# A change to a kernel

A Trainium2 kernel in raw Bass. Each change is traced through the code before it is run; then its result is given, and at the end why.

## The inputs

From the reference program:

~~~python
kernel_name = 'mk_conv_seq_d4_conv_nchw1024_r4_b827c9'
~~~

The reference program's inputs, by name, type and shape:

~~~text
x: float32 [1, 256, 32, 32]
L0_conv_mask: float32 [1, 4, 8, 8]
L0_conv_w1: float32 [64, 64, 1, 1]
L0_conv_w2: float32 [64, 16, 3, 3]
L0_conv_w3: float32 [256, 16, 1, 1]
L1_conv_w1: float32 [64, 256, 1, 1]
L1_conv_gn1_scale: float32 [64]
L1_conv_gn1_bias: float32 [64]
L1_conv_w_off: float32 [27, 64, 3, 3]
L1_conv_b_off: float32 [27]
L1_conv_w2: float32 [64, 64, 3, 3]
L1_conv_gn2_scale: float32 [64]
L1_conv_gn2_bias: float32 [64]
L1_conv_w3: float32 [256, 64, 1, 1]
L1_conv_gn3_scale: float32 [256]
L1_conv_gn3_bias: float32 [256]
L2_conv_w1: float32 [64, 256, 1, 1]
L2_conv_b1: float32 [64]
L2_conv_w_off: float32 [18, 64, 3, 3]
L2_conv_b_off: float32 [18]
L2_conv_w2: float32 [64, 64, 3, 3]
L2_conv_b2: float32 [64]
L2_conv_w3: float32 [256, 64, 1, 1]
L2_conv_b3: float32 [256]
L3_conv_theta_w: float32 [16, 256]
L3_conv_theta_b: float32 [16]
L3_conv_phi_w: float32 [16, 256]
L3_conv_phi_b: float32 [16]
L3_conv_g_w: float32 [16, 256]
L3_conv_g_b: float32 [16]
L3_conv_w_w: float32 [256, 16]
L3_conv_w_b: float32 [256]
L3_conv_bn_gamma: float32 [256]
L3_conv_bn_beta: float32 [256]
~~~

## The kernel

This version passes the check below. Parts that the changes do not touch are left out, as marked.

~~~python
from contextlib import ExitStack
import concourse.bass as bass
from concourse import mybir
F32 = mybir.dt.float32
F32R = mybir.dt.float32r
I32 = mybir.dt.int32
ALU = mybir.AluOpType
ACT = mybir.ActivationFunctionType
P = 128
C = 256
CT = C // P
H = W = 32
N = H * W
HALF = N // 2
TILES = N // P
ROWS = P // W
HID = 64
TAPS = 9
DENSE = 2
GTAPS = TAPS - DENSE
PAIRS = GTAPS // 2
CHUNKS = DENSE * TILES
PARTS = [(0, 4), (4, GTAPS)]
UNITS = len(PARTS) * TILES
IDLE = [13, 6, 14, 8, 12, 8, 10, 2, 6, 2, 4, 2, 3, 3, 1, 1]
LAG = 2
BESIDE = [0, 0, 1, 1, 2, 1, 1, 2, 1, 1, 2, 1, 1, 2, 0, 0]
RESIDUAL = [1, 0, 1, 2]
AHEAD = 2
FIRST_TAP_ENDS = [sum(BESIDE[:u + 1]) >= TILES for u in range(UNITS)].index(True)
PREPARE = [(-1, -1, -1), (3, FIRST_TAP_ENDS - AHEAD, 5)]
HRING = 3
SRING = 4
CORNERS = 4
PATCH = CORNERS * HID
PW = W + 2
GROUPS0 = 4
G0 = HID // GROUPS0
D = 16
EPS = 1e-5
MAGIC = 1.5 * 2.0 ** 23
SLOT = 32
RUN = N // P
RING = 5
TPAD = H
FIRST = [("w1c", CT * G0), ("w1m", CT * GROUPS0), ("mask", 64), ("w2c", TAPS * G0),
         ("w2m", GROUPS0), ("w3c", HID), ("w3m", GROUPS0), ("ident", P)]
SECOND = [("g2", P), ("g8", P), ("base", 3 * TILES * TAPS), ("dbase", 3 * CHUNKS), ("sel", 3 * DENSE), ("ramp", W + P),
          ("b1w1", CT * HID), ("b1off", TAPS * 27), ("b1boff", 27), ("b1w2", (PAIRS + 1) * HID), ("b1wd", DENSE * HID), ("b1w3", C),
          ("gn1s", 1), ("gn1b", 1), ("gn2s", 1), ("gn2b", 1), ("gn3s", CT), ("gn3b", CT),
          ("b2w1", CT * HID), ("b2off", TAPS * 18), ("b2boff", 18), ("b2w2", (PAIRS + 1) * HID), ("b2wd", DENSE * HID), ("b2w3", C),
          ("b2b1", 1), ("b2b2", 1), ("b2b3", CT),
          ("tpgw", CT * 4 * D), ("pgb", 2 * D), ("thb", 1), ("www", C),
          ("bns", CT), ("bnb", CT)]
B_C1 = 0
B_OM = 2
B_ST = [2, 3]
B_SMALL = 3
B_OFF = 4
B_V = 0
B_D = [4, 5]
B_Y = 6
B_C3 = 4
def width(fields):
    return sum(n for _, n in fields)
def conv_chain(nc, x_in, first_in, second_in, wb_in, out):
    with ExitStack() as ctx:
        def sb(name, shape, dt=F32):
            return ctx.enter_context(nc.sbuf_tensor(name, shape, dt))
        def sem(name):
            return ctx.enter_context(nc.semaphore(name))
# ... lines 72 to 79 left out
        for tile, fields in ((first, FIRST), (second, SECOND)):
            at = 0
            for name, n in fields:
                fld[name] = tile[:, at:at + n]
                at += n
        ident = fld["ident"]
        mask_x = sb("mask_x", [HID, 8, W])
        mask = sb("mask", [P, N])
        w1bd = sb("w1bd", [P, CT, GROUPS0, G0])
        w2s = sb("w2s", [P, TAPS, 2, HID], F32R)
        w3bd = sb("w3bd", [HID, GROUPS0, HID])
        feat = sb("feat", [HID, N + RUN])
        split = sb("split", [P, PW, PW], F32R)
        offw = [sb(f"offw{b}", [P, TAPS, 4, SLOT], F32R) for b in range(2)]
        om_sb = sb("om_sb", [2 * SLOT, N])
        om_split = sb("om_split", [P, N], F32R)
        m0 = sb("m0", [P, N])
        hid = 3 * [sb("hid", [HID, N])]
        feat_t = sb("feat_t", [P, RUN + 1, HID])
        bias_pos = [sb(f"bias_pos{b}", [P, 3, TILES, TAPS]) for b in range(2)]
        pos = sb("pos", [P, 3, TILES * TAPS])
        low = sb("low", [P, 2, TILES * TAPS])
        row_y = sb("row_y", [P, TILES * TAPS])
        dist = sb("dist", [P, 2, TILES * TAPS])
        absd = sb("absd", [P, 2, 2, TILES * TAPS])
        hat = sb("hat", [P, 2, 2, TILES * TAPS])
        sig = sb("sig", [P, TILES * TAPS])
        corner_w = sb("corner_w", [P, TILES * TAPS * CORNERS])
        hat_m = sb("hat_m", [P, 2, TILES * TAPS])
        idx = [sb(f"idx{b}", [P, TILES * TAPS], I32) for b in range(2)]
        G = sb("G", [P, RING, GTAPS, PATCH])
        GW = sb("GW", [P, CORNERS, GTAPS, HID])
        GA = sb("GA", [P, 2, GTAPS, HID])
        GS = sb("GS", [P, 2, GTAPS, HID])
# ... lines 114 to 116 left out
        V = sb("V", [P, TILES, DENSE, HID])
# ... lines 118 to 125 left out
        S_own = sb("S", [P, N])
        S = [S_own[:], x0[:, 0, :], x0[:, 1, :], mask[:]]
        sT = sb("sT", [P, 2, PAIRS + 1, P])
        st = sb("st", [P, CT, 2, 6])
        mv = sb("mv", [P, CT, 2])
        gm = sb("gm", [P, CT, 2])
        var = sb("var", [P, CT])
        rstd = sb("rstd", [P, CT])
        sc = sb("sc", [P, CT])
        nb = sb("nb", [P, CT])
        zeros = sb("zeros", [P, P])
        warm = sb("warm", [TPAD, 1])
        half_neg = sb("half_neg", [P, CT])
        pgT = feat[0:2 * D]
        pg = sb("pg", [P, TILES, 2 * D])
        th = sb("th", [2 * D, N])
        mt = sb("mt", [D, D])
        at_w = sb("at_w", [D + 1, C])
        ps = ctx.enter_context(nc.psum_tensor("ps", [P, 8, 512], F32))
        table = [nc.dram_tensor(f"table{b}", (TPAD + N, PATCH), F32, kind="Internal").ap()
                 for b in range(2)]
        s_first, s_second, s_wb = sem("s_first"), sem("s_second"), sem("s_wb")
        s_x = [sem(f"s_x{t}") for t in range(CT)]
        s_zero = sem("s_zero")
        s_const = sem("s_const")
        s_wbd = sem("s_wbd")
        s_masked = sem("s_masked")
        s_low = sem("s_low")
        s_d = sem("s_d")
# ... lines 155 to 172 left out
        s_sb = sem("s_sb")
        s_tr = sem("s_tr")
        s_om = sem("s_om")
        s_ftA, s_ftD = sem("s_ftA"), sem("s_ftD")
        s_tab = [sem(f"s_tab{b}") for b in range(2)]
        s_pos, s_idx, s_dist, s_abs = sem("s_pos"), sem("s_idx"), sem("s_dist"), sem("s_abs")
        s_hat, s_sig, s_w4 = sem("s_hat"), sem("s_sig"), sem("s_w4")
        s_gather = [[[sem(f"s_gather{b}_{t}_{part}") for part in range(len(PARTS))]
                     for t in range(TILES)] for b in range(2)]
        s_gw = sem("s_gw")
# ... lines 183 to 207 left out
        block = ctx.enter_context(nc.Block())
        def half(ap, h):
            return ap[:, h * HALF:(h + 1) * HALF]
        def half_rows(h):
            return slice(1 + h * H // 2, 1 + (h + 1) * H // 2)
        def as_rows(ap):
            return ap.rearrange("p (y x) -> p y x", x=W)
        def quarter(m, h):
            return ps[:, B_C3 + 2 * m + h, :]
        def chunks_at(u):
            return range(sum(BESIDE[:u]), sum(BESIDE[:u + 1]))
        def prepared_at(u, b):
            return [(i, axis) for i in range(DENSE) for axis in range(3 - b)
                    if PREPARE[i][axis] == u]
        QUARTERS = [(h, m) for h in range(2) for m in range(CT)]
        LAST_QUARTERS = [(0, 1), (0, 0), (1, 0), (1, 1)]
        order = [(b, i, axis, h) for b in range(2) for i in range(DENSE)
                 for axis in range(0, 3 - b, 2) for h in range(2)]
        def turn(*which):
            return order.index(which) % len(B_D), order.index(which) // len(B_D)
        def table_view(tab, row, side):
            return tab[row:row + N, side * P:(side + 1) * P].rearrange("(p j) e -> p j e", j=RUN)
        def table_source():
            ap = feat_t[:, 0:RUN, :]
            return bass.AP(ap.tensor, ap.offset, [list(ap.ap[0]), [HID, RUN], [1, 2 * HID]])
        @block.sync
        def _(sp):
            sp.dma_start(first[:], first_in).then_inc(s_first, 16)
            sp.dma_start(x0[:, 1, :], x_in[1]).then_inc(s_x[1], 16)
            sp.dma_start(second[:], second_in).then_inc(s_second, 16)
            sp.dma_start(at_w[D:D + 1, :], wb_in).then_inc(s_wb, 16)
            sp.wait_ge(s_zero, 1)
            for b in range(2):
                sp.dma_start(table[b][0:TPAD, 0:P], zeros[0:TPAD]).then_inc(s_tab[b], 16)
                sp.dma_start(table[b][N:N + TPAD, P:PATCH], zeros[0:TPAD]).then_inc(s_tab[b], 16)
            for b in range(2):
                sp.wait_ge(s_ftA, b + 1)
                sp.wait_ge(s_ftD, b + 1)
                sp.dma_start(table_view(table[b], TPAD, 0), table_source()).then_inc(s_tab[b], 16)
            for h, m in QUARTERS:
                sp.wait_ge(s_yo[m], h + 1)
                sp.dma_start(half(out[m], h), half(yo[:, m, :], h)).then_inc(s_out, 16)
            sp.wait_ge(s_out, 16 * len(QUARTERS))
        @block.gpsimd
        def _(pool):
            pool.memset(zeros[:], 0.0).then_inc(s_zero, 1)
            pool.memset(split[:].bitcast(F32), 0.0).then_inc(s_const, 1)
            for b in range(2):
                pool.memset(offw[b][:].bitcast(F32), 0.0).then_inc(s_const, 1)
            pool.memset(feat[:, N:], 0.0).then_inc(s_const, 1)
            pool.memset(half_neg[:], -0.5).then_inc(s_const, 1)
            pool.memset(th[:], 1.0).then_inc(s_const, 1)
            def power(norm, p, m):
                pool.wait_ge(s_var, norm)
                pool.tensor_tensor(rstd[0:p, 0:m], var[0:p, 0:m], half_neg[0:p, 0:m],
                                   ALU.pow).then_inc(s_pow, 1)
            def gathers(b):
                pool.wait_ge(s_tab[b], 64)
                for t in range(TILES):
                    done = b * TILES + t
                    if t % (TILES // 2) == 0:
                        pool.wait_ge(s_idx, 2 * b + t // (TILES // 2) + 1)
                    if done >= RING:
                        pool.wait_ge(s_gw, len(PARTS) * (done - RING + 1))
                    for k in range(GTAPS):
                        n = t * TAPS + k
                        pool.indirect_dma_start(
                            out=G[:, done % RING, k, :], out_offset=None, in_=table[b],
                            in_offset=bass.IndirectOffsetOnAxis(ap=idx[b][:, n:n + 1], axis=0),
                        ).then_inc(s_gather[b][t][int(k >= PARTS[1][0])], 16)
            power(1, HID, 1)
            gathers(0)
            power(2, HID, 1)
            power(3, P, CT)
            gathers(1)
            power(4, P, CT)
        @block.vector
        def _(dve):
            steps = [0]
            bias_steps = [0]
            def then(ins):
                steps[0] += 1
                ins.then_inc(s_d, 1)
                dve.wait_ge(s_d, steps[0])
            def channel_stats(norm, p, m):
                for i in range(m):
                    then(dve.bn_aggr(mv[0:p, i, :], st[0:p, i, :, :].rearrange("p a b -> p (a b)")))
                for i in range(m):
                    ins = dve.scalar_tensor_tensor(out=mv[0:p, i, 1:2], in0=mv[0:p, i, 0:1],
                                                   scalar=mv[0:p, i, 0:1], in1=mv[0:p, i, 1:2],
                                                   op0=ALU.mult, op1=ALU.add)
                    ins.then_inc(s_mv, 1) if i == m - 1 else then(ins)
            def scale_bias(norm, p, m, mean, gamma, beta):
                then(dve.tensor_scalar(nb[0:p, 0:m], mean, -1.0, None, ALU.mult))
                dve.wait_ge(s_pow, norm)
                then(dve.tensor_tensor(sc[0:p, 0:m], rstd[0:p, 0:m], gamma, ALU.mult))
                for i in range(m):
                    dve.scalar_tensor_tensor(out=nb[0:p, i:i + 1], in0=nb[0:p, i:i + 1],
                                             scalar=sc[0:p, i:i + 1], in1=beta[:, i:i + 1],
                                             op0=ALU.mult, op1=ALU.add).then_inc(s_sb, 1)
                bias_steps[0] += m
                dve.wait_ge(s_sb, bias_steps[0])
            def group_norm(norm, p, m, gamma, beta):
                dve.wait_ge(s_gm, norm)
                then(dve.tensor_copy(gm[0:p, 0:m, :],
                                     ps[0:p, B_OM, 0:2 * m].rearrange("p (m s) -> p m s", s=2)))
                for i in range(m):
                    then(dve.scalar_tensor_tensor(out=var[0:p, i:i + 1], in0=gm[0:p, i, 0:1],
                                                  scalar=gm[0:p, i, 0:1], in1=gm[0:p, i, 1:2],
                                                  op0=ALU.mult, op1=ALU.subtract))
                dve.tensor_scalar(var[0:p, 0:m], var[0:p, 0:m], -1.0, EPS, ALU.mult,
                                  ALU.add).then_inc(s_var, 1)
                scale_bias(norm, p, m, gm[0:p, 0:m, 0], gamma, beta)
# ... lines 321 to 357 left out
            dve.tensor_copy(sel[:].rearrange("p d a q -> p (d a) q"),
                            fld["sel"][:, :, None].to_broadcast([P, 3 * DENSE, P])).then_inc(s_sel, 1)
            dve.tensor_copy(ramp[:], fld["ramp"][0:1, :]).then_inc(s_sel, 1)
            dbase = fld["dbase"].rearrange("p (a d t) -> p a d t", a=3, d=DENSE)
            def offset_operands(b):
                bo = fld[f"b{b + 1}boff"].rearrange("p (a k) -> p a k", k=TAPS)
                dve.tensor_tensor(dbias[b][:, 0:3 - b], dbase[:, 0:3 - b],
                                  bo[:, 0:3 - b, GTAPS:, None].to_broadcast([P, 3 - b, DENSE, TILES]),
                                  ALU.add).then_inc(s_dbias, 1)
                n = (3 - b) * TAPS
                for a in range(3 - b):
                    dve.tensor_tensor(bias_pos[b][:, a], base[:, a],
                                      bo[:, a, None, :].to_broadcast([P, TILES, TAPS]),
                                      ALU.add).then_inc(s_bpos, 1)
                w = fld[f"b{b + 1}off"].rearrange("p (t o) -> p t o", o=n)
                then(dve.tensor_copy(offw[b][:, :, 0, 0:n], w))
                dve.tensor_tensor(offw[b][:, :, 1, 0:n], w, offw[b][:, :, 0, 0:n].bitcast(F32),
                                  ALU.subtract).then_inc(s_offw, 1)
            offset_operands(0)
            for h in range(2):
                dve.wait_ge(s_low, h + 1)
                then(dve.tensor_tensor(half(m0[0:HID], h), ps[0:HID, B_OM + h, :],
                                       half(m0[0:HID], h), ALU.add))
                dve.scalar_tensor_tensor(out=half(hid[0], h), in0=half(m0[0:HID], h), scalar=0.0,
                                         in1=half(mask[0:HID], h), op0=ALU.max,
                                         op1=ALU.mult).then_inc(s_hid[0], 1)
            for q, (h, m) in enumerate(QUARTERS):
                if m:
                    dve.wait_ge(s_c3[0], q + 1)
                    dve.tensor_scalar(half(x1[:, m, :], h), quarter(m, h), 0.0, None,
                                      ALU.max).then_inc(s_xd[0], 1)
            offset_operands(1)
            def split_image(b):
                for h in range(2):
                    rows = slice(1 + h * H // 2, 1 + (h + 1) * H // 2)
                    src = as_rows(half(feat, h))
                    dve.wait_ge(s_pad[b], h + 1)
                    hi = split[0:HID, rows, 1:1 + W]
                    dve.tensor_copy(hi, src).then_inc(s_hi[b], 1)
                    dve.wait_ge(s_hi[b], h + 1)
                    dve.tensor_tensor(split[HID:P, rows, 1:1 + W], src, hi.bitcast(F32),
                                      ALU.subtract).then_inc(s_lo[b], 1)
            def sampling(b):
                axes = 3 - b
                dve.wait_ge(s_tr, b + 1)
                dve.tensor_copy(feat_t[:, RUN, :], ps[:, B_C1 + 1, 0:HID]).then_inc(s_ftD, 1)
                if b:
                    dve.wait_ge(s_w4, 1)
                if not b:
                    dve.wait_ge(s_bpos, 5)
                for h in range(2):
                    om = (ps[:, B_OM + h, 0:TILES * SLOT]
                          .rearrange("p (t s o) -> p t s o", s=2, o=SLOT))
                    tiles = slice(h * TILES // 2, (h + 1) * TILES // 2)
                    n = slice(h * TILES // 2 * TAPS, (h + 1) * TILES // 2 * TAPS)
                    dve.wait_ge(s_om, 2 * b + h + 1)
                    out_pos = pos[:, 0:axes, n].rearrange("p a (t k) -> p t a k", k=TAPS)
                    for part, other in enumerate((bias_pos[b][:, 0:axes, tiles]
                                                  .rearrange("p a t k -> p t a k"), out_pos)):
                        dve.tensor_tensor(
                            out_pos,
                            om[:, :, part, 0:axes * TAPS].rearrange("p t (a k) -> p t a k", k=TAPS),
                            other, ALU.add).then_inc(s_pos, 1)
                        dve.wait_ge(s_pos, 4 * b + 2 * h + part + 1)
                    then(dve.tensor_scalar(low[:, :, n], pos[:, 0:2, n], -0.5, 0.0, ALU.add, ALU.max))
                    then(dve.tensor_scalar(low[:, :, n], low[:, :, n], MAGIC, MAGIC + W - 2,
                                           ALU.add, ALU.min))
                    then(dve.tensor_scalar(row_y[:, n], low[:, 1, n], MAGIC - TPAD // W, float(W),
                                           ALU.subtract, ALU.mult))
                    dve.scalar_tensor_tensor(out=idx[b][:, n], in0=low[:, 0, n], scalar=MAGIC,
                                             in1=row_y[:, n], op0=ALU.subtract,
                                             op1=ALU.add).then_inc(s_idx, 1)
                for h in range(2):
                    dve.wait_ge(s_omhi, 2 * b + h + 1)
                    dve.tensor_tensor(half(om_split[2 * SLOT:], h), half(om_sb, h),
                                      half(om_split[0:2 * SLOT], h).bitcast(F32),
                                      ALU.subtract).then_inc(s_omlo, 1)
                dve.scalar_tensor_tensor(out=dist[:], in0=low[:], scalar=MAGIC, in1=pos[:, 0:2],
                                         op0=ALU.subtract, op1=ALU.subtract).then_inc(s_dist, 1)
                dve.wait_ge(s_hat, b + 1)
                hy = hat[:, :, 1, :]
                if b == 0:
                    dve.wait_ge(s_sig, 1)
                    then(dve.tensor_tensor(hat_m[:], hat[:, :, 1, :],
                                           sig[:, None, :].to_broadcast([P, 2, TILES * TAPS]), ALU.mult))
                    hy = hat_m[:]
                w4 = corner_w[:].rearrange("p (n y x) -> p n y x", x=2, y=2)
                hx = hat[:, :, 0, :]
                dve.tensor_tensor(
                    w4, hx.rearrange("p r n -> p n r")[:, :, None, :].to_broadcast([P, TILES * TAPS, 2, 2]),
                    hy.rearrange("p r n -> p n r")[:, :, :, None].to_broadcast([P, TILES * TAPS, 2, 2]),
                    ALU.mult).then_inc(s_w4, 1)
                dve.wait_ge(s_w4, b + 1)
            def modulate(i):
                dve.wait_ge(s_hx, i + 1)
                for h in range(2):
                    n, count = turn(0, i, 2, h)
                    dve.wait_ge(s_free[n], count + 1)
                dve.tensor_tensor(hat_x[:, i], hat_x[:, i], mod_x[:], ALU.mult).then_inc(s_hxm, 1)
                dve.wait_ge(s_hxm, i + 1)
            def hidden_stats(h):
                dve.wait_ge(s_c2[1], h + 1)
                then(dve.bn_stats(st[0:HID, 0, h, :], ps[0:HID, B_C1 + h, :]))
            def weigh(b):
                for h in range(2):
# ... lines 463 to 465 left out
                def product(c):
                    cd = b * CHUNKS + c
                    if c % TILES == 0:
                        if b == 0:
                            modulate(c // TILES)
                        else:
                            dve.wait_ge(s_hx, DENSE + c // TILES + 1)
                    dve.wait_ge(s_hy, cd + 1)
                    if cd >= SRING:
                        dve.wait_ge(s_dense, cd - SRING + 1)
                    dve.tensor_tensor(S[cd % SRING], hat_y[cd % HRING], hat_x[:, c // TILES],
                                      ALU.mult).then_inc(s_S, 1)
                for u in range(UNITS):
                    if u == UNITS - 1 and not b:
                        hidden_stats(0)
                    chunks = list(chunks_at(u + 1))
                    t, part = divmod(u, len(PARTS))
                    k0, k1 = PARTS[part]
                    done = b * UNITS + u
                    w = corner_w[:, (t * TAPS + k0) * CORNERS:(t * TAPS + k1) * CORNERS]
                    dve.wait_ge(s_gather[b][t][part], 16 * (k1 - k0))
                    if done >= 2:
                        dve.wait_ge(s_gs, done - 1)
                    dve.tensor_tensor(
                        GW[:, :, k0:k1].rearrange("p c k e -> p k c e"),
                        G[:, (b * TILES + t) % RING, k0:k1].rearrange("p k (c e) -> p k c e", e=HID),
                        w.rearrange("p (k c) -> p k c", c=CORNERS)[:, :, :, None]
                        .to_broadcast([P, k1 - k0, CORNERS, HID]), ALU.mult).then_inc(s_gw, 1)
                    if chunks:
                        product(chunks.pop(0))
# ... lines 496 to 533 left out
            for h in range(2):
                dve.wait_ge(s_pgm, h + 1)
                tiles = slice(h * TILES // 2, (h + 1) * TILES // 2)
                dve.tensor_tensor(pg[:, tiles], ps[:, B_OM + h, 0:TILES * D]
                                  .rearrange("p (t e) -> p t e", e=2 * D),
                                  fld["pgb"][:, None, :].to_broadcast([P, TILES // 2, 2 * D]),
                                  ALU.add).then_inc(s_pg, 1)
            dve.wait_ge(s_mtm, 1)
            dve.tensor_scalar(mt[:], ps[0:D, B_SMALL, 0:D], 1.0 / N, None, ALU.mult).then_inc(s_mt, 1)
            dve.wait_ge(s_atm, 1)
            dve.tensor_copy(at_w[0:D, :], ps[0:D, B_SMALL, 0:C]).then_inc(s_at, 1)
            for q, (h, m) in enumerate(QUARTERS):
                dve.wait_ge(s_wy, q + 1)
                then(dve.bn_stats(st[:, m, h, :], quarter(m, h)))
            for m in range(CT):
                then(dve.bn_aggr(mv[:, m, :], st[:, m, :, :].rearrange("p a b -> p (a b)")))
            dve.tensor_scalar(var[:], mv[:, :, 1], EPS, None, ALU.add).then_inc(s_var, 1)
            scale_bias(4, P, CT, mv[:, :, 0], fld["bns"], fld["bnb"])
            for h in range(2):
                dve.scalar_tensor_tensor(out=half(yo[:, 1, :], h), in0=quarter(1, h),
                                         scalar=sc[:, 1:2], in1=half(x3[:, 1, :], h),
                                         op0=ALU.mult, op1=ALU.add).then_inc(s_finD, 1)
                dve.wait_ge(s_finA, h + 1)
                dve.tensor_tensor(half(yo[:, 0, :], h), half(yo[:, 0, :], h), half(x3[:, 0, :], h),
                                  ALU.add).then_inc(s_yo[0], 1)
        @block.scalar
        def _(act):
            act.dma_start(x0[:, 0, :], x_in[0]).then_inc(s_x[0], 16)
            act.wait_ge(s_zero, 1)
            act.activation(warm[:], zeros[0:TPAD, 0:1], ACT.Sigmoid)
            act.wait_ge(s_const, 1)
            for h in range(2):
                act.wait_ge(s_masked, h + 1)
                act.activation(split[0:HID, half_rows(h), 1:1 + W], as_rows(half(m0[0:HID], h)),
                               ACT.Copy).then_inc(s_hi[0], 1)
            for h in range(2):
                act.wait_ge(s_c2[0], h + 1)
                act.activation(half(m0[0:HID], h), ps[HID:P, B_OM + h, :], ACT.Copy).then_inc(s_low, 1)
            for q, (h, m) in enumerate(QUARTERS):
                if not m:
                    act.wait_ge(s_c3[0], q + 1)
                    act.activation(half(x1[:, m, :], h), quarter(m, h), ACT.Relu).then_inc(s_xa[0], 1)
            def features(b, scale, bias):
                for h in range(2):
                    act.wait_ge(s_c1[b], h + 1)
                    act.activation(half(feat, h), ps[0:HID, B_C1 + h, :], ACT.Relu,
                                   scale=scale, bias=bias).then_inc(s_pad[b], 1)
            def sampling(b):
                act.wait_ge(s_tr, b + 1)
                act.activation(feat_t[:, 0:RUN, :], ps[:, B_C1, :].rearrange("p (j e) -> p j e", e=HID),
                               ACT.Copy).then_inc(s_ftA, 1)
                act.wait_ge(s_ftA, b + 1)
                act.wait_ge(s_ftD, b + 1)
                act.dma_start(table_view(table[b], 0, 1), table_source()).then_inc(s_tab[b], 16)
                for h in range(2):
                    act.wait_ge(s_omc, 2 * b + h + 1)
                    act.activation(half(om_sb, h), ps[0:2 * SLOT, B_OFF + h, :],
                                   ACT.Copy).then_inc(s_omA, 1)
                for h in range(2):
                    act.wait_ge(s_omA, 2 * b + h + 1)
                    act.activation(half(om_split[0:2 * SLOT], h), half(om_sb, h),
                                   ACT.Copy).then_inc(s_omhi, 1)
                if b == 0:
                    act.wait_ge(s_pos, 4)
                    act.activation(sig[:], pos[:, 2], ACT.Sigmoid).then_inc(s_sig, 1)
                act.wait_ge(s_dist, b + 1)
                for r in range(2):
                    act.activation(absd[:, r], dist[:], ACT.Abs, bias=float(r)).then_inc(s_abs, 1)
                act.wait_ge(s_abs, 2 * b + 2)
                act.activation(hat[:], absd[:], ACT.Relu, scale=-1.0, bias=1.0).then_inc(s_hat, 1)
# ... lines 604 to 618 left out
            def prepare_modulation(b, i):
                if i:
                    act.wait_ge(s_hxm, i)
                for h in range(2):
                    n, count = turn(b, i, 2, h)
                    act.wait_ge(s_full[n], count + 1)
                    act.activation(half(mod_x, h), ps[:, B_D[n], :], ACT.Sigmoid,
                                   bias=dbias[b][:, 2, i, 0:1]).then_inc(s_free[n], 1)
            def prepare(b, u):
                for i, axis in prepared_at(u, b):
                    if axis == 0:
                        prepare_x(b, i)
                    if axis == 2:
                        prepare_modulation(b, i)
# ... lines 633 to 645 left out
            def hidden(h):
                act.wait_ge(s_c2[2], h + 1)
                act.activation(half(hid[2], h), ps[0:HID, B_C1 + h, :], ACT.Relu,
                               bias=fld["b2b2"][0:HID]).then_inc(s_hid[2], 1)
            def result(h):
                act.wait_ge(s_c3[2], LAST_QUARTERS.index((h, 0)) + 1)
                act.activation(half(x3[:, 0, :], h), quarter(0, h), ACT.Relu,
                               bias=fld["b2b3"][:, 0:1]).then_inc(s_xa[2], 1)
            def phi_g(h):
                act.wait_ge(s_tpg, h + 1)
                act.activation(half(pgT, h), ps[2 * D:4 * D, B_C1 + h, :], ACT.Copy).then_inc(s_pgT, 1)
            def samples(b):
                act.wait_ge(s_dbias, 2)
# ... lines 659 to 677 left out
            for q, (h, m) in enumerate(QUARTERS):
                act.wait_ge(s_t[1], q + 1)
                act.activation(half(x2[:, m, :], h), half(x2[:, m, :], h), ACT.Relu,
                               bias=nb[:, m:m + 1]).then_inc(s_xd[1] if m else s_xa[1], 1)
            features(2, 1.0, fld["b2b1"][0:HID])
            sampling(1)
# ... lines 684 to 689 left out
            for h in range(2):
                act.activation(half(th[0:D], h), ps[0:D, B_C1 + h, :], ACT.Identity,
                               bias=fld["thb"][0:D]).then_inc(s_th, 1)
            act.wait_ge(s_sb, 1 + 1 + CT + CT)
            for h in range(2):
# ... lines 695 to 697 left out
                act.activation(half(yo[:, 1, :], h), half(yo[:, 1, :], h), ACT.Identity,
                               bias=nb[:, 1:2]).then_inc(s_yo[1], 1)
        @block.tensor
        def _(pe):
            def keep_clock(bank, n, operand=ident):
                for _ in range(n):
                    pe.matmul(ps[:, bank, 0:P], operand, operand, start=True, stop=True)
            def conv1(b, weights, src, ready):
                m = weights.shape[2]
                for h in range(2):
                    for t in range(CT):
                        pe.wait_ge(ready[t], h + 1)
                        mm = pe.matmul(ps[0:m, B_C1 + h, :], weights[:, t, :], half(src[:, t, :], h),
                                       start=(t == 0), stop=(t == CT - 1))
                    mm.then_inc(s_c1[b], 1)
            def residual(src, quarters):
                for h, m in quarters:
                    pe.matmul(quarter(m, h), ident, half(src[:, m, :], h), start=True, stop=False)
            def conv3(b, weights, start):
                for h in range(2):
                    pe.wait_ge(s_hid[b], h + 1)
                    for m in range(CT):
                        pe.matmul(quarter(m, h), weights[:, m * P:(m + 1) * P], half(hid[b], h),
                                  start=start, stop=True).then_inc(s_c3[b], 1)
            def group_stats(norm, p, m, matrix):
                pe.wait_ge(s_mv, norm)
                pe.matmul(ps[0:p, B_OM, 0:2 * m], matrix[0:p, 0:p],
                          mv[0:p, 0:m, :].rearrange("p m s -> p (m s)"),
                          start=True, stop=True).then_inc(s_gm, 1)
            def features(b):
                pe.wait_ge(s_pad[b + 1], 2)
                for j in range(RUN + 1):
                    tr = pe.transpose(ps[:, B_C1 + j // RUN, (j % RUN) * HID:(j % RUN + 1) * HID],
                                      feat[:, j:j + (P - 1) * RUN + 1:RUN], ident[0:HID, 0:HID])
                tr.then_inc(s_tr, 1)
                keep_clock(7, IDLE[10 + b])
                pe.wait_ge(s_offw, b + 1)
                def to_pixels(h):
                    pe.wait_ge(s_omA, 2 * b + h + 1)
                    for t in range(TILES // 2):
                        om = pe.transpose(ps[:, B_OM + h, t * 2 * SLOT:(t + 1) * 2 * SLOT],
                                          half(om_sb, h)[:, t * P:(t + 1) * P],
                                          ident[0:2 * SLOT, 0:2 * SLOT])
                    om.then_inc(s_om, 1)
                for h in range(2):
                    for k in range(TAPS):
                        if h == 0 and k % 6 == 0:
                            pe.wait_ge(s_lo[b + 1], k // 6 + 1)
                        r = h * H // 2 + k // 3
                        om = pe.matmul(ps[:, B_OFF + h, :],
                                       offw[b][:, k].rearrange("p s o -> p (s o)"),
                                       split[:, r:r + H // 2, k % 3:k % 3 + W],
                                       start=(k == 0), stop=(k == TAPS - 1))
                        if h and k == 3:
                            to_pixels(0)
                    om.then_inc(s_omc, 1)
                to_pixels(1)
            def last_conv3(h, m):
                pe.wait_ge(s_hid[2], h + 1)
                pe.matmul(quarter(m, h), fld["b2w3"][0:HID, m * P:(m + 1) * P], half(hid[2], h),
                          start=False, stop=True).then_inc(s_c3[2], 1)
            def deform(b, weights, dense_weights):
                w = weights.rearrange("p (q o) -> p q o", o=HID)
                for h in range(2):
                    for t in range(4):
                        mm = pe.matmul(ps[:, B_V + h, t * P:(t + 1) * P],
                                       feat[:, (4 * h + t) * P:(4 * h + t + 1) * P],
                                       dense_weights[0:HID, :], start=True, stop=True)
                    mm.then_inc(s_V, 1)
                def positions(u):
                    for i, axis in prepared_at(u, b):
                        for h in range(2):
                            if axis == 1:
                                dst, full = ps[:, B_Y + h, :], s_y
                                if b + i:
                                    pe.wait_ge(s_ny, b * CHUNKS + i * TILES)
                            else:
                                n, count = turn(b, i, axis, h)
                                dst, full = ps[:, B_D[n], :], s_full[n]
                                if count:
                                    pe.wait_ge(s_free[n], count)
                            mm = pe.matmul(dst, sel[:, i, axis, :], half(om_split, h),
                                           start=True, stop=(axis == 2))
                            if axis < 2:
                                own = (ramp[:, None, 0:W] if axis == 0
                                       else ramp[:, h * H // 2:(h + 1) * H // 2, None])
                                mm = pe.matmul(dst, ramp[:, W:],
                                               own.to_broadcast([1, H // 2, W]),
                                               start=False, stop=True)
                            mm.then_inc(full, 1)
                def dense(c):
                    pe.wait_ge(s_S, b * CHUNKS + c + 1)
                    for h in range(2):
                        mm = pe.matmul(ps[0:HID, B_C1 + h, :], V[:, c % TILES, c // TILES, :],
                                       half(S[(b * CHUNKS + c) % SRING], h), start=(c == 0),
                                       stop=(c == CHUNKS - 1 and h == 0))
                        if c == CHUNKS - 1 and h == 0:
                            mm.then_inc(s_c2[b + 1], 1)
                    mm.then_inc(s_dense, 1)
                def pairs(u):
                    return range(u % 2 * 2, u % 2 * 2 + 2)
                def contract(u):
                    t = u // len(PARTS)
                    pe.wait_ge(s_sT, b * UNITS + u + 1)
                    for q in pairs(u):
                        mm = pe.matmul(ps[0:HID, B_C1 + t // 4, t % 4 * P:(t % 4 + 1) * P], w[:, q, :],
                                       sT[:, t % 2, q], start=False, stop=(u == UNITS - 1 and q == PAIRS))
                    if u == UNITS - 1:
                        mm.then_inc(s_c2[b + 1], 1)
# ... lines 807 to 810 left out
                def residual_at(u):
                    i = u - (UNITS - len(RESIDUAL))
                    return QUARTERS[sum(RESIDUAL[:i]):sum(RESIDUAL[:i + 1])] if i >= 0 else []
# ... lines 814 to 841 left out
            def theta_phi_g(h):
                first = [m for half_of, m in LAST_QUARTERS if half_of == h]
                for i in first:
                    pe.wait_ge(s_xd[2] if i else s_xa[2], h + 1)
                    mm = pe.matmul(ps[0:4 * D, B_C1 + h, :], tpgw[:, i, :], half(x3[:, i, :], h),
                                   start=(i == first[0]), stop=(i == first[-1]))
                mm.then_inc(s_tpg, 1)
            def phi_g_to_pixels(h):
                pe.wait_ge(s_pgT, h + 1)
                for t in range(TILES // 2):
                    tr = pe.transpose(ps[:, B_OM + h, t * 2 * D:(t + 1) * 2 * D],
                                      half(pgT, h)[:, t * P:(t + 1) * P], ident[0:2 * D, 0:2 * D])
                tr.then_inc(s_pgm, 1)
            pe.wait_ge(s_zero, 1)
            keep_clock(7, IDLE[0], zeros[:])
            pe.wait_ge(s_first, 16)
# ... lines 858 to 939 left out
        for axis in range(3):
# ... lines 941 to 946 left out
def pack(fields, parts):
    import numpy as np
    packed = np.zeros((P, width(fields)), np.float32)
    at = 0
    for name, n in fields:
        a = parts[name]
        a = a.reshape(a.shape[0], -1)
        packed[:a.shape[0], at:at + a.shape[1]] = a
        at += n
    return packed
def lay_out(i):
    import numpy as np
    def col(v):
        return v.reshape(-1, P).T
    def twice(v):
        return np.concatenate([v, v]).reshape(P, 1)
    def taps(w):
        return np.tile(w.reshape(w.shape[0], HID, TAPS).transpose(1, 2, 0), (2, 1, 1))
    def channels(w):
        return w.reshape(w.shape[0], CT, P).transpose(2, 1, 0)
    def dense(w):
        return w.reshape(HID, HID, TAPS)[:, :, GTAPS:].transpose(1, 2, 0)
    def pairs(w):
        w = w.reshape(HID, HID, TAPS).transpose(2, 1, 0)[:GTAPS]
        w = np.concatenate([w[:-1], np.zeros_like(w[:1]), w[-1:]], 0)
        return w.reshape(PAIRS + 1, P, HID).transpose(1, 0, 2)
    def rows(v):
        return np.broadcast_to(v.reshape(1, -1), (P, v.size))
    xy = [2 * k + 1 for k in range(TAPS)] + [2 * k for k in range(TAPS)]
# ... lines 976 to 981 left out
    parts.update({
        "w1c": w1, "mask": np.tile(np.repeat(m, G0, 0), (2, 1)), "w2c": w2, "w3c": w3,
# ... lines 984 to 1002 left out
def kernel(**inputs):
# ... lines 1004 to 1009 left out
    args = [nc.dram_tensor(k, a.shape, mybir.dt.from_np(a.dtype), kind="ExternalInput").ap()
            for k, a in arrays.items()]
    out = nc.dram_tensor("out", (CT, P, N), F32, kind="ExternalOutput").ap()
# ... lines 1013 to 1016 left out
~~~

## The check

Each version is built for the chip and then run in the instruction-level simulator with its race detector on. The run must end, and the outputs must be finite and agree with the reference within bounds. A version can fail by a data race, a semaphore race, a deadlock, NaN or inf, wrong values, a read of memory that it has not written, or a refusal by the build. The simulator fills memory that was never written with NaN and refuses most reads of bytes that still belong to an earlier tile.

## Change 1, to the kernel above

~~~diff
--- before.py
+++ after.py
@@ -42,7 +42,6 @@
 SLOT = 32
 RUN = N // P
 RING = 5
-TPAD = H
 FIRST = [("w1c", CT * G0), ("w1m", CT * GROUPS0), ("mask", 64), ("w2c", TAPS * G0),
          ("w2m", GROUPS0), ("w3c", HID), ("w3m", GROUPS0), ("ident", P)]
 SECOND = [("g2", P), ("g8", P), ("base", 3 * TILES * TAPS), ("dbase", 3 * CHUNKS), ("sel", 3 * DENSE), ("ramp", W + P),
@@ -88,14 +87,14 @@
         w1bd = sb("w1bd", [P, CT, GROUPS0, G0])
         w2s = sb("w2s", [P, TAPS, 2, HID], F32R)
         w3bd = sb("w3bd", [HID, GROUPS0, HID])
-        feat = sb("feat", [HID, N + RUN])
+        feat = sb("feat", [HID, N + W])
         split = sb("split", [P, PW, PW], F32R)
         offw = [sb(f"offw{b}", [P, TAPS, 4, SLOT], F32R) for b in range(2)]
         om_sb = sb("om_sb", [2 * SLOT, N])
         om_split = sb("om_split", [P, N], F32R)
         m0 = sb("m0", [P, N])
         hid = 3 * [sb("hid", [HID, N])]
-        feat_t = sb("feat_t", [P, RUN + 1, HID])
+        feat_t = sb("feat_t", [P, RUN, 2, HID])
         bias_pos = [sb(f"bias_pos{b}", [P, 3, TILES, TAPS]) for b in range(2)]
         pos = sb("pos", [P, 3, TILES * TAPS])
         low = sb("low", [P, 2, TILES * TAPS])
@@ -134,7 +133,7 @@
         sc = sb("sc", [P, CT])
         nb = sb("nb", [P, CT])
         zeros = sb("zeros", [P, P])
-        warm = sb("warm", [TPAD, 1])
+        warm = sb("warm", [H, 1])
         half_neg = sb("half_neg", [P, CT])
         pgT = feat[0:2 * D]
         pg = sb("pg", [P, TILES, 2 * D])
@@ -142,7 +141,7 @@
         mt = sb("mt", [D, D])
         at_w = sb("at_w", [D + 1, C])
         ps = ctx.enter_context(nc.psum_tensor("ps", [P, 8, 512], F32))
-        table = [nc.dram_tensor(f"table{b}", (TPAD + N, PATCH), F32, kind="Internal").ap()
+        table = [nc.dram_tensor(f"table{b}", (N // 2, 2, P), F32, kind="Internal").ap()
                  for b in range(2)]
         s_first, s_second, s_wb = sem("s_first"), sem("s_second"), sem("s_wb")
         s_x = [sem(f"s_x{t}") for t in range(CT)]
@@ -225,25 +224,23 @@
                  for axis in range(0, 3 - b, 2) for h in range(2)]
         def turn(*which):
             return order.index(which) % len(B_D), order.index(which) // len(B_D)
-        def table_view(tab, row, side):
-            return tab[row:row + N, side * P:(side + 1) * P].rearrange("(p j) e -> p j e", j=RUN)
-        def table_source():
-            ap = feat_t[:, 0:RUN, :]
-            return bass.AP(ap.tensor, ap.offset, [list(ap.ap[0]), [HID, RUN], [1, 2 * HID]])
+        def table_rows(tab, part):
+            rows = tab.rearrange("r s e -> (r s) e").rearrange("(p j) e -> p j e", j=RUN)
+            return rows[:, part * RUN // 2:(part + 1) * RUN // 2, :]
+        def table_source(part):
+            return (feat_t[:, part * RUN // 2:(part + 1) * RUN // 2]
+                    .rearrange("p j s e -> p j (s e)"))
         @block.sync
         def _(sp):
             sp.dma_start(first[:], first_in).then_inc(s_first, 16)
             sp.dma_start(x0[:, 1, :], x_in[1]).then_inc(s_x[1], 16)
             sp.dma_start(second[:], second_in).then_inc(s_second, 16)
             sp.dma_start(at_w[D:D + 1, :], wb_in).then_inc(s_wb, 16)
-            sp.wait_ge(s_zero, 1)
-            for b in range(2):
-                sp.dma_start(table[b][0:TPAD, 0:P], zeros[0:TPAD]).then_inc(s_tab[b], 16)
-                sp.dma_start(table[b][N:N + TPAD, P:PATCH], zeros[0:TPAD]).then_inc(s_tab[b], 16)
             for b in range(2):
                 sp.wait_ge(s_ftA, b + 1)
+                sp.dma_start(table_rows(table[b], 0), table_source(0)).then_inc(s_tab[b], 16)
                 sp.wait_ge(s_ftD, b + 1)
-                sp.dma_start(table_view(table[b], TPAD, 0), table_source()).then_inc(s_tab[b], 16)
+                sp.dma_start(table_rows(table[b], 1), table_source(1)).then_inc(s_tab[b], 16)
             for h, m in QUARTERS:
                 sp.wait_ge(s_yo[m], h + 1)
                 sp.dma_start(half(out[m], h), half(yo[:, m, :], h)).then_inc(s_out, 16)
@@ -262,7 +259,7 @@
                 pool.tensor_tensor(rstd[0:p, 0:m], var[0:p, 0:m], half_neg[0:p, 0:m],
                                    ALU.pow).then_inc(s_pow, 1)
             def gathers(b):
-                pool.wait_ge(s_tab[b], 64)
+                pool.wait_ge(s_tab[b], 32)
                 for t in range(TILES):
                     done = b * TILES + t
                     if t % (TILES // 2) == 0:
@@ -273,7 +270,7 @@
                         n = t * TAPS + k
                         pool.indirect_dma_start(
                             out=G[:, done % RING, k, :], out_offset=None, in_=table[b],
-                            in_offset=bass.IndirectOffsetOnAxis(ap=idx[b][:, n:n + 1], axis=0),
+                            in_offset=bass.IndirectOffsetOnAxis(ap=idx[b][:, n:n + 1], axis=1),
                         ).then_inc(s_gather[b][t][int(k >= PARTS[1][0])], 16)
             power(1, HID, 1)
             gathers(0)
@@ -399,8 +396,9 @@
                                       ALU.subtract).then_inc(s_lo[b], 1)
             def sampling(b):
                 axes = 3 - b
-                dve.wait_ge(s_tr, b + 1)
-                dve.tensor_copy(feat_t[:, RUN, :], ps[:, B_C1 + 1, 0:HID]).then_inc(s_ftD, 1)
+                dve.wait_ge(s_tr, 2 * b + 2)
+                dve.tensor_copy(feat_t[:, RUN // 2:].rearrange("p j s e -> p (j s e)"),
+                                ps[:, B_C1 + 1, :]).then_inc(s_ftD, 1)
                 if b:
                     dve.wait_ge(s_w4, 1)
                 if not b:
@@ -422,7 +420,7 @@
                     then(dve.tensor_scalar(low[:, :, n], pos[:, 0:2, n], -0.5, 0.0, ALU.add, ALU.max))
                     then(dve.tensor_scalar(low[:, :, n], low[:, :, n], MAGIC, MAGIC + W - 2,
                                            ALU.add, ALU.min))
-                    then(dve.tensor_scalar(row_y[:, n], low[:, 1, n], MAGIC - TPAD // W, float(W),
+                    then(dve.tensor_scalar(row_y[:, n], low[:, 1, n], MAGIC, float(W),
                                            ALU.subtract, ALU.mult))
                     dve.scalar_tensor_tensor(out=idx[b][:, n], in0=low[:, 0, n], scalar=MAGIC,
                                              in1=row_y[:, n], op0=ALU.subtract,
@@ -441,11 +439,11 @@
                     then(dve.tensor_tensor(hat_m[:], hat[:, :, 1, :],
                                            sig[:, None, :].to_broadcast([P, 2, TILES * TAPS]), ALU.mult))
                     hy = hat_m[:]
-                w4 = corner_w[:].rearrange("p (n y x) -> p n y x", x=2, y=2)
+                w4 = corner_w[:].rearrange("p (n x y) -> p n x y", x=2, y=2)
                 hx = hat[:, :, 0, :]
                 dve.tensor_tensor(
-                    w4, hx.rearrange("p r n -> p n r")[:, :, None, :].to_broadcast([P, TILES * TAPS, 2, 2]),
-                    hy.rearrange("p r n -> p n r")[:, :, :, None].to_broadcast([P, TILES * TAPS, 2, 2]),
+                    w4, hx.rearrange("p r n -> p n r")[:, :, :, None].to_broadcast([P, TILES * TAPS, 2, 2]),
+                    hy.rearrange("p r n -> p n r")[:, :, None, :].to_broadcast([P, TILES * TAPS, 2, 2]),
                     ALU.mult).then_inc(s_w4, 1)
                 dve.wait_ge(s_w4, b + 1)
             def modulate(i):
@@ -560,7 +558,7 @@
         def _(act):
             act.dma_start(x0[:, 0, :], x_in[0]).then_inc(s_x[0], 16)
             act.wait_ge(s_zero, 1)
-            act.activation(warm[:], zeros[0:TPAD, 0:1], ACT.Sigmoid)
+            act.activation(warm[:], zeros[0:H, 0:1], ACT.Sigmoid)
             act.wait_ge(s_const, 1)
             for h in range(2):
                 act.wait_ge(s_masked, h + 1)
@@ -579,12 +577,9 @@
                     act.activation(half(feat, h), ps[0:HID, B_C1 + h, :], ACT.Relu,
                                    scale=scale, bias=bias).then_inc(s_pad[b], 1)
             def sampling(b):
-                act.wait_ge(s_tr, b + 1)
-                act.activation(feat_t[:, 0:RUN, :], ps[:, B_C1, :].rearrange("p (j e) -> p j e", e=HID),
+                act.wait_ge(s_tr, 2 * b + 1)
+                act.activation(feat_t[:, 0:RUN // 2].rearrange("p j s e -> p (j s e)"), ps[:, B_C1, :],
                                ACT.Copy).then_inc(s_ftA, 1)
-                act.wait_ge(s_ftA, b + 1)
-                act.wait_ge(s_ftD, b + 1)
-                act.dma_start(table_view(table[b], 0, 1), table_source()).then_inc(s_tab[b], 16)
                 for h in range(2):
                     act.wait_ge(s_omc, 2 * b + h + 1)
                     act.activation(half(om_sb, h), ps[0:2 * SLOT, B_OFF + h, :],
@@ -726,10 +721,15 @@
                           start=True, stop=True).then_inc(s_gm, 1)
             def features(b):
                 pe.wait_ge(s_pad[b + 1], 2)
-                for j in range(RUN + 1):
-                    tr = pe.transpose(ps[:, B_C1 + j // RUN, (j % RUN) * HID:(j % RUN + 1) * HID],
-                                      feat[:, j:j + (P - 1) * RUN + 1:RUN], ident[0:HID, 0:HID])
-                tr.then_inc(s_tr, 1)
+                for j in range(RUN):
+                    for side in range(2):
+                        at = (2 * j + side) % RUN * HID
+                        first_col = j + side * W
+                        tr = pe.transpose(ps[:, B_C1 + j // (RUN // 2), at:at + HID],
+                                          feat[:, first_col:first_col + (P - 1) * RUN + 1:RUN],
+                                          ident[0:HID, 0:HID])
+                    if j % (RUN // 2) == RUN // 2 - 1:
+                        tr.then_inc(s_tr, 1)
                 keep_clock(7, IDLE[10 + b])
                 pe.wait_ge(s_offw, b + 1)
                 def to_pixels(h):
@@ -759,6 +759,7 @@
             def deform(b, weights, dense_weights):
                 w = weights.rearrange("p (q o) -> p q o", o=HID)
                 for h in range(2):
+                    pe.wait_ge(s_ftD if h else s_ftA, b + 1)
                     for t in range(4):
                         mm = pe.matmul(ps[:, B_V + h, t * P:(t + 1) * P],
                                        feat[:, (4 * h + t) * P:(4 * h + t + 1) * P],
~~~

### Trace

1. The diff in order.
 - `TPAD` goes; `warm` and its ACT input become `H` = 32 rows.
 - `feat` grows from 1032 to 1056 columns; `feat_t` goes from `[P, 9, 64]` to `[P, 8, 2, 64]`.
 - `table[b]` goes from (1056, 256) to (512, 2, 128).
 - `table_rows` and `table_source` replace the views; SP drops the zero-row DMAs and their `s_zero` wait, and writes two parts per block.
 - Pool waits `s_tab[b]` for 32, not 64; the gather uses `axis=1`.
 - DVE waits `s_tr` at `2b+2` and copies all of bank 1; `row_y` loses its pad row; `corner_w` becomes (x y).
 - ACT waits `s_tr` at `2b+1`, copies bank 0, and loses its two waits and its table DMA.
 - PE makes 16 transposes with two increments, and `deform` waits on `s_ftA`/`s_ftD`.

2. Transpose bounds. `first_col = j + side * W`, step 8, 128 values. j=0, side 0 reads 0..1016; j=3, side 1 reads 35..1051; j=7, side 1 reads 39..1055. The slice end is 39+1016+1 = 1056, exactly the new width. Each output has 128 partitions and 64 columns.

3. Are columns 1024..1055 written? `pool.memset(feat[:, N:], 0.0)` covers all 32 under the same `s_const` increment. The old j=8 transpose already read column 1024 from that memset. Any explicit `s_const` wait by PE is in left-out lines, but it would order the same single instruction. `pgT` is written through `half`, so it stays below 1024. The new tail columns have a writer.

4. PSUM positions. `at = (2 * j + side) % RUN * HID`: j=0 gives 0 and 64, j=3 gives 384 and 448, all in bank 0; j=4 gives 0 and 64 in bank 1, j=7 ends at column 511. All 512 columns of both banks are written. Transposes do not accumulate across each other, as each element has one writer here.

5. Semaphore `s_tr`. Increments sit after j=3 and j=7: 1 and 2 for b=0, 3 and 4 for b=1. ACT waits 1 then 3, DVE 2 then 4. Could ACT read bank 0 while PE writes? PE is then on bank 1, and the Trainium skill's PSUM page says different banks do not collide. The increment is on the matmul itself, and matmuls complete in program order, so 1 implies all eight of bank 0. ACT reading bank 0 beside DVE reading bank 1 is also two banks.

6. The removed ACT wait on `s_ftD`. It previously also told PE, through `s_omA`, that DVE had left bank 1. Who orders the V matmuls now? `pe.wait_ge(s_ftD if h else s_ftA, b + 1)` stands before each half: h=0 writes bank 0 after ACT's copy, h=1 writes bank 1 after DVE's. Counts are 1 and 2, one increment per block on each. In `features`, the intervening PE writes use banks 2, 3, 4, 5 and 7. Bank reuse is closed directly.

7. Could those waits deadlock? PE reaches them after giving both `s_tr` increments. ACT's and DVE's copies come first in their `sampling`, needing only `s_tr`. Neither needs V. No cycle in the printed order.

8. Contents of `feat_t`. ACT fills `[:, 0:4]`, 4*2*64 = 512 elements, from bank 0; DVE fills `[:, 4:8]` from bank 1. So `feat_t[p, j, 0]` is pixel 8p+j and `[p, j, 1]` is that pixel plus 32. Both engines may read PSUM and write SBUF.

9. Table write. `table_rows` flattens to 1024 rows of 128, splits into p=128 and j=8, and takes j 0..3 or 4..7; `table_source(part)` has shape [128, 4, 128]. Dim 0 carries the partitions alone. Part 0 needs only ACT and waits `s_ftA`; part 1 needs only DVE and waits `s_ftD`. Together all 1024 rows are written, so no zero rows are needed.

10. `s_tab[b]`. Two DMAs of 16 make 32 and Pool waits for all 32, the full total, so the warning of the DMA page on intermediate values of a shared semaphore does not bite. Nothing else printed increments it.

11. Reuse of `feat_t` at b=1. Can ACT overwrite it while table 0 is being read? Pool's gathers for b=0 follow `s_tab[0] >= 32`, DVE follows the gathers, and the second block's features follow block 0's result before the later `s_tr`. The chain predates the change and includes both new DMAs.

12. Gather addresses. `row_y` = (y+MAGIC-MAGIC)*32 and `idx` = 32y+x. With `axis=1` of (512, 2, 128) the step is the trailing extent, 128 elements. The destination `G[:, slot, k, :]` holds 256 elements, so index n brings rows n and n+1: f(n), f(n+32), f(n+1), f(n+33). The clamp at 30 gives at most 990; rows 990 and 991 lie inside 1024. Is an index above the axis extent 2 refused? No bounds limit is passed in the call, and the Trainium skill does not say; address arithmetic is sound.

13. Corner order. The patch is (x0y0, x0y1, x1y0, x1y1), x outer. `corner_w` as `(n x y)` with `hx[..., None]` and `hy[:, :, None, :]` gives the same order. GW splits c from G and from w identically. Old corner order was y outer with the old table; the pair changed together. `dist` uses `low` and MAGIC only, so the dropped pad row does not reach it.

14. Removed SP wait on `s_zero`. SP no longer reads `zeros`; ACT and PE keep their own waits before using it.

15. Space. `feat` adds 96 bytes and `feat_t` 1792 per partition, 1888 in all. The total rests partly on left-out allocations and cannot be formed. This remains a small unknown for the build.

16. Weighing. The riskiest access is the overlapping gather with `axis=1`; its maximum of row 991 closes it, and the matched `(n x y)` weights keep the values. PSUM reuse is closed by the added `deform` waits. No fault was found, so the forecast is a pass, with the builder's treatment of the gather axis and the space total as residual risks.

Verdict before the run: it passes the check (chance of passing: 80 in 100).

### Result

The version passed the check.

## Why change 1 passed

A near version failed with a data race:

~~~text
PsumBankConflict: PSUM bank conflict (core 0): PE WRITE(ps) and the earlier DVE READ(ps) both use PSUM bank 1, partitions 0-31, and nothing orders them: the earlier instruction is DVE instruction #47 and engine PE is only synchronized with DVE instructions through #46.
Prior Instruction I-530 : DVE TensorCopy wait:S[s_tr]>=2 out=[dt.float32@feat_t_set+512:[[1024, 128], [1, 512]]] in=[dt.float32@ps_set+512:[[4096, 128], [1, 512]]]  update:S[s_ftD]++1
[cut]
~~~

From that version to this one:

~~~diff
--- before.py
+++ after.py
@@ -760,4 +760,5 @@
                 w = weights.rearrange("p (q o) -> p q o", o=HID)
                 for h in range(2):
+                    pe.wait_ge(s_ftD if h else s_ftA, b + 1)
                     for t in range(4):
                         mm = pe.matmul(ps[:, B_V + h, t * P:(t + 1) * P],
~~~

The weak point is reuse of `B_V = 0`, banks 0 and 1, which `B_C1 = 0` also names. DVE reads bank 1 into `feat_t[:, RUN // 2:]`, then PE's `deform` writes bank 1 with the dense-tap matmuls.

In the kernel before, ACT waited `s_ftD` ahead of its table DMA. The later `s_omA` increments, which PE awaits in `to_pixels`, therefore carried DVE's finish to PE. The change removes that ACT wait.

What replaces it is `pe.wait_ge(s_ftD if h else s_ftA, b + 1)`, the line the near version lacks. Its message names the earlier party: the DVE TensorCopy that reads `ps_set+512`, 512 columns of bank 1, and increments `s_ftD`. PE was synchronized only through DVE #46, and that copy is #47. The cut message does not identify the PE write; it is likely the h=1 matmul into `ps[:, B_V + h, ...]`.

For bank 0, PE's `s_omA` waits already follow ACT's copy in ACT's FIFO, so the `s_ftA` half is likely spare (not run).

The deciding rule is the Trainium skill's PSUM page: two engines on one bank and quadrant need ordering. The message agrees.

On a chip. No chip run of this version is shown, and a pass in the simulator leaves that open.

The trace in hindsight. The forecast was right. Step 6 decided it: it traced the lost path from `s_ftD` through `s_omA` and closed bank 1 with the added wait in `deform`.

Step 13 is false where it says "`dist` uses `low` and MAGIC only": the instruction also takes `in1=pos[:, 0:2]`. The dropped pad row still does not reach it, since only `row_y` held that term.

Step 11 and part of step 3 rested on left-out lines, and step 15 on a total that cannot be formed. The pass settles, for the build and simulator, the space doubt of step 15 and the `axis=1` doubt of step 12.

To carry over. When a change removes one engine's wait, list which other engines learned of that event through its later increments, and check that each still has an ordering before it rewrites the same PSUM bank.
